# A change to a kernel

A Trainium2 kernel in raw Bass. Each change is traced through the code before it is run; then its result is given, and at the end why.

## The inputs

The reference program's inputs, by name, type and shape:

~~~text
x: float32 [4, 256, 64, 64]
L0_conv_Wq: float32 [32, 256]
L0_conv_Wk: float32 [32, 256]
L0_conv_Wv: float32 [256, 256]
L0_conv_Wo: float32 [256, 256]
L0_conv_gamma: float32 [1]
L1_conv_mag_w: float32 [256, 256]
L1_conv_mag_b: float32 [256]
L1_conv_phase_w: float32 [512, 512]
L1_conv_phase_b: float32 [512]
L1_conv_mag_gamma: float32 [256]
L1_conv_mag_beta: float32 [256]
L1_conv_mag_mean: float32 [256]
L1_conv_mag_var: float32 [256]
L1_conv_phase_gamma: float32 [512]
L1_conv_phase_beta: float32 [512]
L1_conv_phase_mean: float32 [512]
L1_conv_phase_var: float32 [512]
L1_conv_alpha: float32 [1]
~~~

## The kernel

This version passes the check below. Parts that the changes do not touch are left out, as marked.

~~~python
import concourse.bass as bass
from concourse import mybir
from contextlib import ExitStack
B, C, HW = 4, 256, 64 * 64
DQK = 32
CT = C // 128
CH = 512
NCH = HW // CH
MT = HW // 128
SUB = CH // 128
ALL = B * NCH
ROWS, WID = CH // 64, 64
LOWN = CH // 4
SCALE = DQK ** -0.5
EPS = 1e-5
SHIFT = 9.0
# ... lines 17 to 35 stand in the diff
class Plan:
    def __init__(self, steps, before=None):
        self.numbered, self.number = {}, {}
        for t, tasks in sorted(steps.items()):
            self.numbered[t] = [(len(self.number) + i, task) for i, task in enumerate(tasks)]
            self.number.update({task: n for n, task in self.numbered[t]})
        self.uses = len(self.number) // 2
        assert len(self.number) % 2 == 0
        kind, turns = before or (None, 0)
        self.first = kind.first + turns if kind else 0
        self.start = kind.start + kind.uses * turns if kind else 0
def steps_with_maxima(steps, negmax_after=1):
    left = list(MAXIMA)
    t = 3
    while left:
        for _ in range(2 if t in DOUBLE else 1):
            j, m = left.pop(0)
            assert m not in TURNED or t > LOW_AT[slot_of(j, m)]
            steps.setdefault(t, []).append(("max", j, m))
# ... lines 55 to 61 stand in the diff
FINAL = Plan({4: [("y", 0)], 5: [("y", 1)], 19: [("low", 0)], 20: [("low", 1)], 21: [("high", 0)], 23: [("high", 1)]},
             before=(LAST, NCH - 1))
TAIL = Plan({0: [("y", 0), ("y", 1), ("low", 0), ("low", 1), ("high", 0), ("high", 1)]}, before=(FINAL, 1))
MAXIMA_BY_KEYS = [(j, m) for m in range(NCH) for j in range(SUB)]
FIRST = [("wu", 0), ("wu", 1)] + [("max",) + jm for jm in MAXIMA_BY_KEYS] + [("negmax",)]
def attention_conv(nc, x, wqk, wv, wo, phase_w, mag_w, params, gamma, alpha, out, q_dram):
    f32, f32r, f16 = mybir.dt.float32, mybir.dt.float32r, mybir.dt.float16
    ALU, ACT, AX = mybir.AluOpType, mybir.ActivationFunctionType, mybir.AxisListType
    ds = bass.ds
    x_v = x.rearrange("b (t p) (k n) -> b k p t n", p=128, n=CH)
    out_v = out.rearrange("b (t p) (k n) -> b k p t n", p=128, n=CH)
    ctx = ExitStack()
    with ctx:
        def sb(name, shape, dt=f32):
            return ctx.enter_context(nc.sbuf_tensor(name, shape, dt))
        def sem(name):
            return ctx.enter_context(nc.semaphore(name))
        kst = sb("kst", [128, 2 * HW], f32r)
        uh_flat, ul_flat = sb("uh", [128, MT * UW], f16), sb("ul", [128, MT * C], f16)
        uh = uh_flat[:, :].rearrange("p (m n) -> p m n", n=UW)
        ul = ul_flat[:, :].rearrange("p (m n) -> p m n", n=C)
        uh_next_flat, ul_next_flat = sb("uh_next", [128, SUB * UW], f16), sb("ul_next", [128, SUB * C], f16)
        uh_next = uh_next_flat[:, :].rearrange("p (m n) -> p m n", n=UW)
        ul_next = ul_next_flat[:, :].rearrange("p (m n) -> p m n", n=C)
        uh_dram = nc.dram_tensor("uh_scratch", (NCH, 128, SUB * UW), f16, kind="Internal").ap()
        ul_dram = nc.dram_tensor("ul_scratch", (NCH, 128, SUB * C), f16, kind="Internal").ap()
        saved = sb("saved", [128, NK, CH])
        pq = sb("pq", [128, RING, 2, CH], f16)
        pt = sb("pt", [128, RING, 2 * SUB, 128], f16)
        wkq = [sb(f"wkq{i}", [128, CT, 4 * DQK], f32r) for i in range(2)]
        wu = [sb(f"wu{i}", [128, CT, C], f32r) for i in range(2)]
        wp = [sb(f"wp{i}", [128, 2 * CT, C], f32r) for i in range(2)]
        wm = [sb(f"wm{i}", [128, CT, C], f32r) for i in range(2)]
        ident = sb("ident", [128, 128])
        par = sb("par", [128, 5, 2, CT])
        var = sb("var", [128, 2, CT])
        half = sb("half", [128, 2, CT])
        spare = sb("spare", [128, 10])
        quarter = sb("quarter", [128, 1])
        rstd = sb("rstd", [128, 2, CT])
        bnA = sb("bnA", [128, 2, CT])
        bnB = sb("bnB", [128, 2, CT])
        al1 = sb("al1", [128, 1])
        gam = sb("gam", [128, 1])
        losel = sb("losel", [128, 1])
        amax = sb("amax", [128, 2, NCH])
        bnd = sb("bnd", [128, 1 + CT])
        bndall = sb("bndall", [128, 1 + CT])
        bndspare = sb("bndspare", [128, 1])
        prod = sb("prod", [128, 1])
        uscale = [sb(f"uscale{i}", [128, 1]) for i in range(2)]
        ogain = sb("ogain", [128, B])
# ... lines 114 to 118 left out
        pmax = sb("pmax", [128, SUB, NCH])
        nmax = sb("nmax", [128, SUB])
        nbias = sb("nbias", [128, SUB])
        p32 = sb("p32", [128, 2, CH])
        ph, pl = sb("ph", [128, 4, CH], f16), sb("pl", [128, 4, CH], f16)
        oraw = sb("oraw", [128, SUB, UW])
        rs = sb("rs", [128, SUB])
        y = sb("y", [128, CT, ROWS, WID])
        low = sb("low", [128, CT, LOWN])
# ... lines 128 to 145 left out
        O = [ctx.enter_context(nc.psum_tensor(f"O{i}", [128, 512], f32)) for i in range(SUB)]
        S = [ctx.enter_context(nc.psum_tensor(f"S{i}", [128, 512], f32)) for i in range(2)]
        M = [ctx.enter_context(nc.psum_tensor(f"M{i}", [128, 512], f32)) for i in range(2)]
        PK = [[O[0], O[1], O[2]], [O[3], S[0], S[1]]]
        w_loaded, conv_w_loaded, par_loaded = sem("w_loaded"), sem("conv_w_loaded"), sem("par_loaded")
        x0_loaded = [sem(f"x0_loaded{c}") for c in range(NCH)]
        scan_loaded, scanned = [sem("scan_even_loaded"), sem("scan_odd_loaded")], sem("scanned")
        xb_loaded, xr_loaded, xs_loaded = sem("xb_loaded"), sem("xr_loaded"), sem("xs_loaded")
        x_hi, x_split = [sem("even_hi"), sem("odd_hi")], [sem("even_split"), sem("odd_split")]
        qsave_ready, qsave_free, qraw_loaded, qst_ready = sem("qsave_ready"), sem("qsave_free"), sem("qraw_loaded"), sem("qst_ready")
        consts, pool_step = sem("consts"), sem("pool_step")
        conv_w_split = sem("conv_w_split")
        w_hi, conv_w_hi, w_split, wu_hi = sem("w_hi"), sem("conv_w_hi"), sem("w_split"), sem("wu_hi")
        bound, reduced, sstep, scaled, dstep = sem("bound"), sem("reduced"), sem("sstep"), sem("scaled"), sem("dstep")
        var_ready, bn_ready = sem("var_ready"), sem("bn_ready")
        proj_filled, proj_hi, proj_free = sem("proj_filled"), sem("proj_hi"), sem("proj_free")
        m_filled = [sem("m0_filled"), sem("m1_filled")]
        m_free = [sem("m0_free"), sem("m1_free")]
        q_hi, k_hi, u_hi, xs_scanned = sem("q_hi"), sem("k_hi"), sem("u_hi"), sem("xs_scanned")
        scanned0 = sem("scanned0")
        nmax_ready, nhi_ready = sem("nmax_ready"), sem("nhi_ready")
        s_filled, probs_ready, lo_ready = sem("s_filled"), sem("probs_ready"), sem("lo_ready")
        slot_probs, slot_low, turn_seen = sem("slot_probs"), sem("slot_low"), sem("turn_seen")
        turned = [sem(f"turned{i}") for i in range(RING)]
        d_weighed, k_weighed, nmax_done, bias_ready = sem("d_weighed"), sem("k_weighed"), sem("nmax_done"), sem("bias_ready")
        pe_started = sem("pe_started")
        u_stored = sem("u_stored")
        u_direct_loaded, u_turned_loaded = sem("u_direct_loaded"), sem("u_turned_loaded")
        o02_out, o13_out, rs_step, on_ready = sem("o02_out"), sem("o13_out"), sem("rs_step"), sem("on_ready")
        pairs_ready, low_ready, high_ready = sem("pairs_ready"), sem("low_ready"), sem("high_ready")
        hh_ready, conv_in = sem("hh_ready"), sem("conv_in")
        zneg_ready = sem("zneg_ready")
        prelu_ready, out_ready, out_stored = sem("prelu_ready"), sem("out_ready"), sem("out_stored")
        low4_ready, rstd_ready, banks_set, pmax_reduced = sem("low4_ready"), sem("rstd_ready"), sem("banks_set"), sem("pmax_reduced")
        FB = (len(FIRST) + 1) // 2, len(FIRST) // 2
        def use(plan, g, n):
            return plan.uses * g + (FB[n % 2] + plan.start - plan.uses * plan.first + n // 2)
        def emptied(eng, plan, g, *tasks):
            for task in tasks:
                n = plan.number[task]
                eng.wait_ge(m_free[n % 2], use(plan, g, n) + 1)
        def kind_of(plan, kind):
            return [task for task in plan.number if task[0] == kind]
        def turns(eng, turn, before_image=None, before_last=None, image_start=None, image_end=None):
            begin, inner = (1 if image_start else 0), (NCH - 1 if image_end else NCH)
            with eng.Fori(0, B // 2 - 1) as pair_i:
                for parity in range(2):
                    if before_image:
                        before_image(pair_i * 2 + parity, parity)
                    if image_start:
                        image_start(pair_i * 2 + parity, pair_i * (2 * NCH) + parity * NCH, parity, scans=True)
                    with eng.Fori(begin, inner) as c:
                        turn(pair_i * (2 * NCH) + parity * NCH + c, parity, c, FULL, scans=True)
                    if image_end:
                        image_end(pair_i * (2 * NCH) + parity * NCH + inner, parity, inner, scans=True)
            if before_image:
                before_image(B - 2, 0)
            if image_start:
                image_start(B - 2, (B - 2) * NCH, 0, scans=False)
            with eng.Fori(begin, inner) as c:
                turn((B - 2) * NCH + c, 0, c, FULL, scans=False)
            if image_end:
                image_end((B - 2) * NCH + inner, 0, inner, scans=False)
            if before_last:
                before_last()
            with eng.Fori(0, NCH - 1) as c:
                turn((B - 1) * NCH + c, 1, c, LAST, scans=False)
# ... lines 213 to 218 left out
        def split_frequencies(eng, ops, plan, g):
            emptied(eng, plan, g, ("y", 1))
# ... lines 221 to 229 left out
            ops.tensor_tensor(low[:, :, :].rearrange("p t n -> p (t n)"),
# ... lines 231 to 233 left out
            for t in range(CT):
                for r in range(2):
                    ins = ops.tensor_tensor(rows(high, t, r), rows(y, t, r), spread(low, t), ALU.subtract)
            ins.then_inc(high_ready, 1)
        def low_conv_in(eng, ops, g):
# ... lines 239 to 244 left out
            ops.tensor_tensor(ll[:, :, :], low[:, :, :], lh[:, :, :].bitcast(f32), ALU.subtract).then_inc(conv_in, 1)
        block = ctx.enter_context(nc.Block())
        @block.sync
        def _(sp):
# ... lines 249 to 275 left out
                    sp.wait_ge(scanned, c + 1)
                    sp.dma_start(scan_x[c % 2], x_v[1, c + 2]).then_inc(scan_loaded[c % 2], 16)
            sp.wait_ge(qsave_free, 16 * (NCH + 1))
            sp.wait_ge(qst_ready, 1)
            fetch_q(1)
            sp.wait_ge(scanned, NCH)
            sp.dma_start(xr[:, :, :], x_v[B - 1, NCH - 1]).then_inc(xr_loaded, 16)
            def turn_slot(g, k):
                sp.wait_ge(slot_low, NK * g + k + 1)
                sp.wait_ge(k_weighed, NK * g + k + 1)
                sp.sem_inc(turn_seen, 1)
                sp.dma_start_transpose(pt[:, k % RING, :, :], pq[:, k % RING, :, :].rearrange("p v n -> p (v n)"))\
                    .then_inc(turned[k % RING], 16)
            def load_u(m, filled):
# ... lines 290 to 296 stand in the diff
                load_u(m, u_turned_loaded)
            def turn(g, parity, c, plan, scans, ends_image=False):
                slot = c if isinstance(c, int) else ds(c, 1)
                flat = (lambda dram: dram[slot]) if isinstance(c, int) else (lambda dram: dram[slot].rearrange("k q n -> (k q) n"))
                if plan is FULL:
                    sp.wait_ge(x_split[0], EVEN_FIRST + g)
                    gk = (g + 1 + NCH) % ALL
                    sp.dma_start(xb[:, :, :], x_v[ds(gk // NCH, 1), ds(gk % NCH, 1)]).then_inc(xb_loaded, 16)
                    sp.wait_ge(qsave_ready, NCH + g + 1)
                    sp.dma_start(flat(q_dram), qsave[96:128, :]).then_inc(qsave_free, 16)
                turn_slot(g, 0)
                if plan is not FINAL:
                    sp.wait_ge(qst_ready, g + 2)
                    if plan is FULL:
# ... lines 311 to 320 stand in the diff
                    gs = (g + 2 * NCH) % ALL
                    sp.dma_start(xr[:, :, :], x_v[ds(gs // NCH, 1), ds(gs % NCH, 1)]).then_inc(xs_loaded, 16)
# ... lines 323 to 337 stand in the diff
                turn_slot(g, 8)
                if ends_image:
                    load_direct_u(g, 2)
                turn_slot(g, 9)
                turn_slot(g, 10)
                if ends_image:
                    load_turned_u(g, TURNED[1])
                turn_slot(g, 11)
                if scans:
                    sp.wait_ge(xs_scanned, g + 2)
                    sp.dma_start(xr[:, :, :], x_v[ds(g // NCH, 1), ds(g % NCH, 1)]).then_inc(xr_loaded, 16)
                turn_slot(g, 12)
                turn_slot(g, 13)
                if ends_image:
                    load_direct_u(g, 3)
                turn_slot(g, 14)
# ... lines 354 to 361 stand in the diff
            sp.dma_start(out_v[B - 1, NCH - 2], z[:, :, :]).then_inc(out_stored, 16)
            for o in range(CT):
                sp.wait_ge(out_ready, ALL + 2 + o)
                sp.dma_start(out_v[B - 1, NCH - 1][:, o], z[:, o, :]).then_inc(out_stored, 16)
            sp.wait_ge(out_stored, 16 * (ALL + 2 + CT))
            sp.wait_ge(xb_loaded, 16 * (1 + ALL - NCH))
            sp.wait_ge(xs_loaded, 16 * (ALL - 2 * NCH))
            for i in range(RING):
                sp.wait_ge(turned[i], 16 * (1 + NK // RING * ALL))
            sp.wait_ge(u_stored, 32 * (1 + ALL - NCH))
            sp.wait_ge(u_direct_loaded, 16 + 128 * (B - 1))
            sp.wait_ge(u_turned_loaded, 16 + 128 * (B - 1))
            sp.wait_ge(xr_loaded, 16 * (1 + ALL))
            sp.wait_ge(qraw_loaded, 16 * 3 * (1 + ALL))
            sp.wait_ge(qsave_free, 16 * (1 + ALL))
        @block.tensor
        def _(pe):
            def wide(bank, stat, mov, last=None):
                products = [(a, b) for pa, pb in ((0, 0), (0, 1), (1, 0)) for a, b in zip(stat[pa], mov[pb])]
                for i, (a, b) in enumerate(products):
                    ins = nc.tensor.matmul(bank, a, b, start=(i == 0), stop=(i == len(products) - 1))
                return ins
            def project_kq(bank, xs):
                return wide(bank[:, :], [[wkq[v][:, t, :] for t in range(CT)] for v in range(2)],
                            [[xs[v][:, t, :] for t in range(CT)] for v in range(2)])
# ... lines 387 to 392 left out
            def transposed(bank, h):
                for j in range(SUB):
                    ins = nc.tensor.transpose(bank[:, j * 128:(j + 1) * 128], oraw[:, j, h * 128:(h + 1) * 128], ident[:, :])
                return ins
            def low_conv(bank, *tiles):
                for i, o in enumerate(tiles):
# ... lines 399 to 410 left out
            def negmax_rows(bank):
                for j in range(SUB):
# ... lines 413 to 422 left out
            nc.tensor.transpose(O[0][:, 0:128], ident[:, :], ident[:, :]).then_inc(pe_started, 1)
# ... lines 424 to 426 left out
            def first_max(m, j):
                n = 2 + j
                pe.wait_ge(m_free[n % 2], SUB // 2 * m + n // 2)
# ... lines 430 to 451 left out
            for m in (NCH - 2, NCH - 1):
                for j in range(SUB):
# ... lines 454 to 460 left out
            def scores(g, parity, i):
                if i >= LEAD:
                    pe.wait_ge(probs_ready, ND * g + i - 1)
                at = parity * HW + i * 128
                nc.tensor.matmul(S[i % 2][:, :], kst[:, at:at + 128], qcur[:, :],
                                 start=True, stop=True).then_inc(s_filled, 1)
            def tasks(g, plan, keys_next, t):
                for n, task in plan.numbered.get(t, []):
# ... lines 469 to 471 left out
                    if kind in ("kq", "u"):
                        pe.wait_ge(x_split[0], EVEN_FIRST + g)
                        ins = project_kq(bank, (xbh, xbl)) if kind == "kq" else project_u(bank, (xbh, xbl), task[1])
# ... lines 475 to 477 left out
                    elif kind == "low":
# ... lines 479 to 481 left out
                        ins = high_conv(bank, task[1])
                    elif kind == "max":
                        _, j, m = task
                        if (j, m) == MAXIMA[0]:
                            pe.wait_ge(qst_ready, g + 2)
                            if plan is FULL:
                                emptied(pe, plan, g, ("kq",))
                        ins = max_scores(bank, j, ds(keys_next + m * CH, CH))
                    else:
                        pe.wait_ge(nmax_ready, g + 2)
                        ins = negmax_rows(bank)
                    ins.then_inc(m_filled[n % 2], 1)
            def weigh_tile(g, i):
                if i == 0:
                    pe.wait_ge(u_direct_loaded, 128 * (g // NCH) + 16)
                pe.wait_ge(lo_ready, ND * g + i + 1)
                for j in range(SUB):
                    if i == 0:
                        pe.wait_ge((o02_out, o13_out)[j % 2], 2 * g + j // 2 + 1)
# ... lines 501 to 513 stand in the diff
                    nc.tensor.matmul(O[j][:, 0:C], pt[:, k % RING, i, :], ul[:, t, :], start=False, stop=False)
                    ins = nc.tensor.matmul(O[j][:, 0:UW], pt[:, k % RING, SUB + i, :], uh[:, t, :],
                                           start=False, stop=(ends and i == SUB - 1))
                ins.then_inc(k_weighed, 1)
            def first_scores(g, parity, plan):
                pe.wait_ge(m_free[1], use(plan, g, 1))
                for t in range(LEAD):
                    scores(g, parity, t)
            def turn(g, parity, c, plan, scans):
                keys_next = pe.snap(((c + (parity * NCH + 1)) // NCH) % 2 * HW) if plan is not FINAL else None
                if plan is FULL:
                    first_scores(g, parity, plan)
                for t, (kind, i) in enumerate(UNITS):
                    if t == 0:
                        tasks(g, plan, keys_next, t)
                    if kind == "d" and i + LEAD < ND:
                        scores(g, parity, i + LEAD)
                    if t > 0:
                        tasks(g, plan, keys_next, t)
                    if t == MT - 1 and plan is LAST:
                        pe.wait_ge(m_free[1], use(plan, g + 1, 1))
                        pe.wait_ge(probs_ready, ND * g + ND)
                        for n in range(LEAD):
                            scores(g + 1, parity, n)
# ... lines 538 to 541 left out
            turns(pe, turn, before_last=lambda: first_scores((B - 1) * NCH, 1, LAST))
            for n, task in TAIL.numbered[0]:
# ... lines 544 to 547 left out
                elif task[0] == "low":
# ... lines 549 to 554 left out
        def _(act):
# ... lines 556 to 568 left out
            def take_projections(i, s, first=False):
                filled = 6 * i + 3 * s
                act.wait_ge(proj_filled, filled + 1)
# ... lines 572 to 576 left out
                for hf in range(2):
                    act.wait_ge(proj_filled, filled + 2 + hf)
                    nc.scalar.activation(uh[:, ds((2 * i + s) * SUB + 2 * hf, 2), 0:C],
# ... lines 580 to 588 left out
            act.wait_ge(qraw_loaded, 16 * 3)
            nc.scalar.activation(qst[0:96, :], qraw[0:96, :], ACT.Copy).then_inc(q_hi, 1)
            with act.Fori(1, NCH // 2 - 1) as i:
                for s, hi in FIRST_HI:
                    take_projections(i, s)
                    nc.scalar.activation(hi, x0[s][:, ds(i + 1, 1)].rearrange("p i t n -> p (i t) n"), ACT.Copy).then_inc(x_hi[s], 1)
            take_projections(NCH // 2 - 1, 0)
            act.wait_ge(xb_loaded, 16)
            nc.scalar.activation(xbh[:, :, :], xb[:, :, :], ACT.Copy).then_inc(x_hi[0], 1)
            take_projections(NCH // 2 - 1, 1)
            act.wait_ge(conv_w_split, CT)
# ... lines 600 to 612 stand in the diff
                nc.scalar.activation(p32[:, i % 2, :], S[i % 2][:, :], ACT.Exp, scale=SCALE).then_inc(probs_ready, 1)
            def slot_probabilities(g, k):
                if k == 0:
                    act.wait_ge(bias_ready, g + 1)
                act.wait_ge(turned[k % RING], 16 * (NK // RING * g + k // RING + 1))
                bias = nbias[:, k % SUB:k % SUB + 1]
                nc.scalar.activation(pq[:, k % RING, 0, :], saved[:, k, :], ACT.Exp, scale=SCALE, bias=bias)
                nc.scalar.activation(saved[:, k, :], saved[:, k, :], ACT.Exp, scale=SCALE, bias=bias).then_inc(slot_probs, 1)
            def take(bank, task, g, parity, c):
                kind = task[0]
                if kind == "kq":
                    nc.scalar.activation(kst[0:96, ds(c * CH + (1 - parity) * HW, CH)], bank[0:96, :], ACT.Copy).then_inc(k_hi, 1)
                    act.wait_ge(qsave_free, 16 * (NCH + g + 1))
                    nc.scalar.activation(qsave[96:128, :], bank[96:128, :], ACT.Copy).then_inc(qsave_ready, 1)
# ... lines 627 to 633 stand in the diff
            def norm_low(bank, g, tiles, free):
                act.wait_ge(out_ready, g + 1)
                for i, o in enumerate(tiles):
                    ins = nc.scalar.activation(zlow[:, o, :], bank[:, i * LOWN:(i + 1) * LOWN], ACT.Identity,
                                               scale=bnA[:, 0, o:o + 1], bias=bnB[:, 0, o:o + 1])
                ins.then_inc(free, 1)
            def norm_high(bank, g, o, free):
                act.wait_ge(out_stored, 16 * g + 32)
                nc.scalar.activation(z[:, o, :], bank[:, :], ACT.Identity, scale=bnA[:, 1, o:o + 1],
                                     bias=bnB[:, 1, o:o + 1]).then_inc(free, 1)
            def round_conv(g):
                act.wait_ge(high_ready, g + 2)
                nc.scalar.activation(hh[:, :, 1:ROWS + 1, :], high[:, :, :, :], ACT.Copy)
# ... lines 647 to 652 stand in the diff
                if plan is not FULL:
                    copy_out(g, 0)
                copy_out(g, 2)
                probabilities(g, 1)
                for t, (unit, i) in enumerate(UNITS):
                    if t > 0 and unit == "d" and i + LEAD < ND:
                        probabilities(g, i + LEAD)
                    for k in range(NK):
                        if EXP_AT[k] == t:
                            slot_probabilities(g, k)
                    for n, task in plan.numbered.get(t, []):
                        bank = M[n % 2]
                        if task[0] in ("kq", "u", "low", "high"):
                            act.wait_ge(m_filled[n % 2], use(plan, g, n) + 1)
                        if task[0] == "low":
# ... lines 668 to 670 left out
                        else:
                            take(bank, task, g, parity, c)
                    if t == 0:
                        probabilities(g, LEAD)
                    if t == 0 and plan is not FINAL:
# ... lines 676 to 678 left out
                    if t == ROUND_X and plan is FULL:
                        act.wait_ge(xb_loaded, (g + 2) * 16)
                        nc.scalar.activation(xbh[:, :, :], xb[:, :, :], ACT.Copy).then_inc(x_hi[0], 1)
                    if t == ROUND_CONV:
# ... lines 683 to 687 left out
            for n, task in TAIL.numbered[0]:
                if task[0] != "y":
                    act.wait_ge(m_filled[n % 2], use(TAIL, ALL, n) + 1)
                    if task[0] == "low":
                        norm_low(M[n % 2], ALL, task[1:], m_free[n % 2])
                    else:
                        norm_high(M[n % 2], ALL, task[1], m_free[n % 2])
        @block.vector
        def _(dve):
            chain = [0]
            def done(ins):
                chain[0] += 1
                ins.then_inc(dstep, 1)
                dve.wait_ge(dstep, chain[0])
            nc.vector.memset(half[:, :, :], -0.5).then_inc(on_ready, 1)
            nc.vector.memset(quarter[:, :], 0.25).then_inc(out_stored, 16)
            nc.vector.memset(uh[:, :, C:C + 1], 1.0).then_inc(qsave_free, 16)
# ... lines 705 to 710 stand in the diff
            nc.vector.memset(spare[:, 5:6], 0.0).then_inc(u_direct_loaded, 16)
            nc.vector.memset(spare[:, 4:5], 0.0).then_inc(u_turned_loaded, 16)
            dve.wait_ge(consts, 1)
            done(nc.vector.tensor_tensor(prod[:, :], ident[:, 96:97], ident[:, 97:98], ALU.add))
            nc.vector.tensor_scalar(kst[96:128, :], ident[96:128, 0:1].to_broadcast([32, 2 * HW]), 0.0,
                                    prod[96:128, 0:1], ALU.mult, ALU.add)
            done(nc.vector.tensor_scalar(losel[:, :], ident[:, 96:97], 1.0, None, ALU.subtract))
            dve.wait_ge(w_hi, 4)
            for s in range(4):
                src = slice(DQK, 2 * DQK) if s < 3 else slice(0, DQK)
                cols = slice(s * DQK, (s + 1) * DQK)
                nc.vector.tensor_tensor(wkq[1][:, :, cols], wraw_qk[:, :, src], wkq[0][:, :, cols].bitcast(f32),
                                        ALU.subtract).then_inc(w_split, 1)
            for n in range(CT):
                dve.wait_ge(wu_hi, n + 1)
                nc.vector.tensor_reduce(bnd[:, 1 + n:2 + n], M[n][:, 0:C], AX.X, ALU.max, apply_absolute_value=True)
# ... lines 727 to 731 left out
            def bound_x(parity):
                nc.vector.tensor_reduce(bnd[:, 0:1], amax[:, parity, :], AX.X, ALU.max).then_inc(bound, 1)
            def find_scale(image, parity):
                dve.wait_ge(reduced, image + 1)
                nc.vector.tensor_tensor(prod[:, :], bndall[:, 1:2], bndall[:, 2:3], ALU.max).then_inc(sstep, 1)
                dve.wait_ge(sstep, 3 * image + 1)
                nc.vector.tensor_tensor(prod[:, :], prod[:, :], bndall[:, 0:1], ALU.mult).then_inc(sstep, 1)
                dve.wait_ge(sstep, 3 * image + 2)
                nc.vector.tensor_scalar(prod[:, :], prod[:, :], C / 2.0 ** 15, 1e-30, ALU.mult, ALU.max).then_inc(sstep, 1)
                dve.wait_ge(sstep, 3 * image + 3)
                gain = ogain[:, ds(image, 1)]
                nc.vector.tensor_tensor(gain, prod[:, :], gam[:, :], ALU.mult)
                nc.vector.reciprocal(uscale[parity][:, :], prod[:, :]).then_inc(scaled, 1)
# ... lines 745 to 750 left out
            find_scale(0, 0)
            def take_projection(i, s, step):
# ... lines 753 to 756 left out
                else:
                    tiles = ds((2 * i + s) * SUB + 2 * (step - 1), 2)
                    nc.vector.scalar_tensor_tensor(ul[:, tiles, :], PK[s][step][:, :].rearrange("p (m n) -> p m n", n=C),
                                                   uscale[0][:, 0:1], uh[:, tiles, 0:C], ALU.mult, ALU.subtract)\
# ... lines 761 to 785 left out
            def first_max(m, j):
                n = 2 + j
                dve.wait_ge(m_filled[n % 2], SUB // 2 * m + n // 2 + 1)
                if isinstance(m, int) and m in TURNED:
# ... lines 790 to 819 left out
            for j in range(SUB):
                ins = nc.vector.memset(O[j][:, C:C + 1], 1.0)
            ins.then_inc(banks_set, 1)
            for m in (NCH - 2, NCH - 1):
                for j in range(SUB):
                    first_max(m, j)
            n = len(FIRST) - 1
            dve.wait_ge(m_free[(n - 1) % 2], (n - 1) // 2 + 1)
            maxima(1)
            dve.wait_ge(m_filled[n % 2], n // 2 + 1)
            nc.vector.tensor_copy(nhi[96:128, :], M[n % 2][96:128, :]).then_inc(nhi_ready, 1)
            start_q()
# ... lines 832 to 838 stand in the diff
                dve.wait_ge(o13_out, 2 * g + 2)
                nc.vector.reciprocal(rs[:, :], oraw[:, :, C]).then_inc(rs_step, 1)
                dve.wait_ge(rs_step, 2 * g + 1)
                gain = ogain[:, ds((g + (ALL - 1)) % ALL // NCH, 1)]
                nc.vector.tensor_tensor(rs[:, :], rs[:, :], gain.to_broadcast([128, SUB]), ALU.mult).then_inc(rs_step, 1)
                dve.wait_ge(rs_step, 2 * g + 2)
                for j in range(SUB):
                    ins = nc.vector.tensor_scalar(oraw[:, j, 0:C], oraw[:, j, 0:C], rs[:, j:j + 1], None, ALU.mult)
                ins.then_inc(on_ready, 1)
            def low_probabilities(g, i):
                dve.wait_ge(probs_ready, ND * g + i + 1)
                nc.vector.tensor_tensor(pl[:, i % 4, :], p32[:, i % 2, :], ph[:, i % 4, :], ALU.subtract).then_inc(lo_ready, 1)
            def slot_low_probabilities(g, k):
                dve.wait_ge(slot_probs, NK * g + k + 1)
                nc.vector.tensor_tensor(pq[:, k % RING, 1, :], saved[:, k, :], pq[:, k % RING, 0, :],
                                        ALU.subtract).then_inc(slot_low, 1)
# ... lines 855 to 860 left out
            def negative_parts(plan, g):
                emptied(dve, plan, g, *kind_of(plan, "low"))
                nc.vector.tensor_scalar(zlneg[:, :, :], zlow[:, :, :], 0.0, al1[:, 0:1], ALU.min, ALU.mult)
                emptied(dve, plan, g, *kind_of(plan, "high"))
                nc.vector.tensor_scalar(zneg[:, :, :], z[:, :, :], 0.0, al1[:, 0:1], ALU.min, ALU.mult).then_inc(zneg_ready, 1)
            def take(n, task, g, parity, c, plan):
                kind, bank, free = task[0], M[n % 2], m_free[n % 2]
                if kind == "kq":
                    dve.wait_ge(k_hi, g + 1)
                    dve.wait_ge(qsave_ready, NCH + g + 1)
                    keys = kst[32:64, ds(c * CH + (1 - parity) * HW, CH)]
                    nc.vector.tensor_tensor(keys, bank[32:64, :], keys.bitcast(f32), ALU.subtract).then_inc(free, 1)
                elif kind == "u":
                    dve.wait_ge(u_hi, 2 * g + 1 + task[1])
                    tiles = slice(2 * task[1], 2 * task[1] + 2)
                    nc.vector.scalar_tensor_tensor(ul_next[:, tiles, :], bank[:, :].rearrange("p (m n) -> p m n", n=C),
                                                   uscale[1 - parity][:, 0:1], uh_next[:, tiles, 0:C], ALU.mult, ALU.subtract)\
                        .then_inc(free, 1)
                elif kind in ("y", "max", "negmax"):
# ... lines 880 to 882 left out
                    elif kind == "max":
                        if task[2] in TURNED:
                            dve.wait_ge(slot_low, NK * g + slot_of(*task[1:]) + 1)
                            saved_max(bank, task[1], task[2], free)
                        else:
                            partial_max(bank, task[1], task[2], free)
                        if task[1:] == MAXIMA[-1]:
                            emptied(dve, plan, g, task)
                            maxima(g + 2)
                    else:
                        nc.vector.tensor_copy(nhi[96:128, :], bank[96:128, :]).then_inc(nhi_ready, 1)
# ... lines 894 to 899 stand in the diff
                copy_out(g, 3)
                if plan is FULL:
                    low_probabilities(g, 0)
                for t in range(MT):
                    if t == MT - 2 and plan is LAST:
                        finish_chunk(g)
                    if t + 1 < MT and UNITS[t + 1][0] == "d":
# ... lines 907 to 916 stand in the diff
                    for n, task in plan.numbered.get(t, []):
                        take(n, task, g, parity, c, plan)
                    for k in range(NK):
                        if LOW_AT[k] == t:
                            slot_low_probabilities(g, k)
                    if t == NEGATIVE:
                        negative_parts(plan, g)
                    if t == QUERIES and plan is not FINAL:
                        dve.wait_ge(s_filled, ND * g + ND)
                        start_q()
                if plan is FULL:
                    finish_chunk(g)
            def before_image(image, parity):
                dve.wait_ge(xs_scanned, image * NCH + 1)
                bound_x(1 - parity)
            turns(dve, turn, before_image,
                  image_start=lambda image, g, parity, scans: turn(g, parity, 0, FULL, scans, scale_of=image))
# ... lines 934 to 942 left out
            emptied(dve, TAIL, ALL, *kind_of(TAIL, "low"))
# ... lines 944 to 946 left out
            for o in range(CT):
                emptied(dve, TAIL, ALL, ("high", o))
# ... lines 949 to 957 left out
        def _(pool):
# ... lines 959 to 962 left out
            nc.gpsimd.memset(spare[:, 1:2], 0.0).then_inc(high_ready, 1)
# ... lines 964 to 1004 left out
            def turn(g, parity, c, plan, scans):
                split_frequencies(pool, nc.gpsimd, plan, g)
                if plan is FULL:
# ... lines 1008 to 1010 left out
            turns(pool, turn, lambda image, parity: reduce_bound(image + 1))
def kernel(**inputs):
# ... lines 1013 to 1017 left out
    laid = {
        "x": a["x"].reshape(B, C, HW),
# ... lines 1020 to 1034 left out
    args.append(nc.dram_tensor("out_y", (B, C, HW), mybir.dt.float32, kind="ExternalOutput").ap())
# ... lines 1036 to 1038 left out
    return r.results[0]["out_y"].reshape(B, C, 64, 64)
~~~

## The check

Each version is built for the chip and then run in the instruction-level simulator with its race detector on. The run must end, and the outputs must be finite and agree with the reference within bounds. A version can fail by a data race, a semaphore race, a deadlock, NaN or inf, wrong values, a read of memory that it has not written, or a refusal by the build. The simulator fills memory that was never written with NaN and refuses most reads of bytes that still belong to an earlier tile.

## Change 1, to the kernel above

~~~diff
--- before.py
+++ after.py
@@ -17,19 +17,14 @@
 EVEN_FIRST = NCH // 2 + 1
 UW = C + 1
 LEAD = 2
-ROUND_X, ROUND_CONV, SCAN, NEGATIVE, QUERIES, RESCALE = 10, 14, 20, 26, 27, 4
+ROUND_X, ROUND_CONV, SCAN, NEGATIVE, QUERIES = 9, 14, 20, 26, 27
 DOUBLE = (11, 13, 15, 16, 18, 25)
 ND, NK = MT // 2, MT // 2
 TURNED = range(NCH // 2, NCH)
 RING = 4
-RISE = 6
-UNITS = [("d", i) for i in range(RISE)]
-for i in range(ND - RISE):
-    UNITS += [("k", i), ("d", RISE + i)]
-UNITS += [("k", k) for k in range(ND - RISE, NK)]
-AT = {unit: t for t, unit in enumerate(UNITS)}
-EXP_AT = [AT["k", k] - 5 for k in range(NK)]
-LOW_AT = [AT["k", k] - (3 if k < ND - RISE else 4) for k in range(NK)]
+UNITS = [unit for i in range(ND) for unit in (("d", i), ("k", i))]
+EXP_AT = [2 * k - 4 for k in range(NK)]
+LOW_AT = [min(2 * k - 2, MT - 5) for k in range(NK)]
 MAXIMA = [(j, m) for j in range(SUB) for m in range(NCH) if m not in TURNED] + [(j, m) for m in TURNED for j in range(SUB)]
 def slot_of(j, m):
     return (m - TURNED[0]) * SUB + j
@@ -55,7 +50,7 @@
         t += 1
     steps[t - 1 + negmax_after] = [("negmax",)]
     return steps
-FULL = Plan(steps_with_maxima({0: [("kq",)], 7: [("u", 0)], 8: [("u", 1)], 5: [("y", 0)], 6: [("y", 1)], 20: [("low", 0)],
+FULL = Plan(steps_with_maxima({0: [("kq",), ("u", 0)], 2: [("u", 1)], 5: [("y", 0)], 6: [("y", 1)], 20: [("low", 0)],
                                21: [("low", 1)], 22: [("high", 0)], 24: [("high", 1)]}, negmax_after=2))
 LAST = Plan(steps_with_maxima({4: [("y", 0)], 5: [("y", 1)], 20: [("low", 0, 1)], 22: [("high", 0)], 24: [("high", 1)]}),
             before=(FULL, ALL - NCH))
@@ -290,7 +285,7 @@
                 sp.dma_start(uh_flat[:, m * SUB * UW:(m + 1) * SUB * UW], uh_dram[m]).then_inc(filled, 16)
                 sp.dma_start(ul_flat[:, m * SUB * C:(m + 1) * SUB * C], ul_dram[m]).then_inc(filled, 16)
             def load_direct_u(g, m):
-                sp.wait_ge(d_weighed, ND * g + SUB * (m + 1))
+                sp.wait_ge(d_weighed, ND * g + ND + SUB * (m + 1))
                 load_u(m, u_direct_loaded)
             def load_turned_u(g, m):
                 sp.wait_ge(k_weighed, NK * g + slot_of(SUB - 1, m) + 1 + RING)
@@ -311,10 +306,18 @@
                         sp.wait_ge(qsave_free, 16 * (NCH + g + 2))
                     fetch_q((c + 2) % NCH if isinstance(c, int) else ds((c + 2) % NCH, 1))
                 turn_slot(g, 1)
+                if plan is FULL:
+                    emptied(sp, plan, g, ("u", 1))
+                    sp.dma_start(flat(uh_dram), uh_next_flat[:, :]).then_inc(u_stored, 16)
+                    sp.dma_start(flat(ul_dram), ul_next_flat[:, :]).then_inc(u_stored, 16)
                 sp.wait_ge(out_ready, g + 1)
                 gp = (g + (ALL - 2)) % ALL
                 sp.dma_start(out_v[ds(gp // NCH, 1), ds(gp % NCH, 1)], z[:, :, :]).then_inc(out_stored, 16)
                 turn_slot(g, 2)
+                if ends_image:
+                    sp.wait_ge(u_stored, 32 * g + 64)
+                    sp.sem_inc(turn_seen, 1)
+                    load_direct_u(g, 0)
                 turn_slot(g, 3)
                 emptied(sp, plan, g, ("y", 1))
                 if scans:
@@ -323,15 +326,10 @@
                 else:
                     sp.dma_start(xr[:, :, :], x_v[ds(g // NCH, 1), ds(g % NCH, 1)]).then_inc(xr_loaded, 16)
                 turn_slot(g, 4)
+                if ends_image:
+                    load_direct_u(g, 1)
                 turn_slot(g, 5)
-                if plan is FULL:
-                    emptied(sp, plan, g, ("u", 1))
-                    sp.dma_start(flat(uh_dram), uh_next_flat[:, :]).then_inc(u_stored, 16)
-                    sp.dma_start(flat(ul_dram), ul_next_flat[:, :]).then_inc(u_stored, 16)
                 turn_slot(g, 6)
-                if ends_image:
-                    load_direct_u(g, 0)
-                    load_direct_u(g, 1)
                 if ends_image:
                     load_turned_u(g, TURNED[0])
                 turn_slot(g, 7)
@@ -354,8 +352,6 @@
                 turn_slot(g, 15)
                 if ends_image:
                     load_turned_u(g, TURNED[2])
-                    sp.wait_ge(u_stored, 32 * g + 64)
-                    sp.sem_inc(turn_seen, 1)
                     load_turned_u(g, TURNED[3])
             turns(sp, turn, image_end=lambda g, parity, c, scans: turn(g, parity, c, FULL, scans, ends_image=True))
             sp.wait_ge(out_ready, ALL + 1)
@@ -501,13 +497,14 @@
                     q = slice(j * 128, (j + 1) * 128)
                     nc.tensor.matmul(O[j][:, 0:UW], ph[:, i % 4, q], uh[:, i, :], start=(i == 0), stop=False)
                     nc.tensor.matmul(O[j][:, 0:C], ph[:, i % 4, q], ul[:, i, :], start=False, stop=False)
-                    ins = nc.tensor.matmul(O[j][:, 0:UW], pl[:, i % 4, q], uh[:, i, :], start=False, stop=False)
+                    ins = nc.tensor.matmul(O[j][:, 0:UW], pl[:, i % 4, q], uh[:, i, :],
+                                           start=False, stop=(i == ND - 1 and j < SUB - 1))
                 ins.then_inc(d_weighed, 1)
             def weigh_slot(g, k):
                 if k == 0:
                     pe.wait_ge(u_turned_loaded, 128 * (g // NCH) + 16)
                 pe.wait_ge(turned[k % RING], 16 * (NK // RING * g + k // RING + 2))
-                j, ends = k % SUB, k >= NK - SUB
+                j, ends = k % SUB, k == NK - 1
                 for i in range(SUB):
                     t = SUB * TURNED[k // SUB] + i
                     nc.tensor.matmul(O[j][:, 0:UW], pt[:, k % RING, i, :], uh[:, t, :], start=False, stop=False)
@@ -600,13 +597,13 @@
             act.wait_ge(bn_ready, 1)
             act.wait_ge(banks_set, 1)
             def copy_out(g, j):
-                act.wait_ge(k_weighed, NK * g + RING - SUB + j + 1)
+                act.wait_ge(d_weighed, ND * g + ND)
                 act.wait_ge(high_ready, g + 1)
                 nc.scalar.activation(oraw[:, j, :], O[j][:, 0:UW], ACT.Copy).then_inc(o02_out, 1)
             def probabilities(g, i):
                 act.wait_ge(s_filled, ND * g + i + 1)
                 if i >= 4:
-                    act.wait_ge(d_weighed, ND * g + i - 3)
+                    act.wait_ge(d_weighed, ND * g + ND + i - 3)
                 nc.scalar.activation(ph[:, i % 4, :], S[i % 2][:, :], ACT.Exp, scale=SCALE)
                 if i >= 2:
                     act.wait_ge(lo_ready, ND * g + i - 1)
@@ -627,7 +624,7 @@
                 elif kind == "u":
                     if task[1] == 0:
                         act.wait_ge(scaled, g // NCH + 2)
-                        act.wait_ge(u_stored, 32 * g + 32)
+                    act.wait_ge(u_stored, 32 * g + 32)
                     nc.scalar.activation(uh_next[:, 2 * task[1]:2 * task[1] + 2, 0:C],
                                          bank[:, :].rearrange("p (m n) -> p m n", n=C),
                                          ACT.Copy, scale=uscale[1 - parity][:, 0:1]).then_inc(u_hi, 1)
@@ -647,6 +644,9 @@
                 nc.scalar.activation(hh[:, :, 0, :], high[:, :, ROWS - 1, :], ACT.Copy)
                 nc.scalar.activation(lh[:, :, :], low[:, :, :], ACT.Copy).then_inc(hh_ready, 1)
             def turn(g, parity, c, plan, scans):
+                for k in range(NK):
+                    if EXP_AT[k] < 0:
+                        slot_probabilities(g, k)
                 if plan is FULL:
                     copy_out(g, 0)
                 probabilities(g, 0)
@@ -705,6 +705,7 @@
             nc.vector.memset(uh_next[:, :, C:C + 1], 1.0).then_inc(u_stored, 32)
             nc.vector.memset(ogain[:, :], 1.0).then_inc(xs_scanned, 1)
             nc.vector.memset(spare[:, 2:3], 0.0).then_inc(proj_free, 4)
+            nc.vector.memset(spare[:, 0:1], 0.0).then_inc(d_weighed, ND)
             nc.vector.memset(spare[:, 3:4], 0.0).then_inc(k_weighed, RING)
             for i in range(RING):
                 nc.vector.memset(spare[:, 6 + i:7 + i], 0.0).then_inc(turned[i], 16)
@@ -832,7 +833,10 @@
             finish_q(M[n % 2], 1, m_free[n % 2])
             dve.wait_ge(scanned, NCH)
             def copy_out(g, j):
-                dve.wait_ge(k_weighed, NK * g + RING - SUB + j + 1)
+                if j < SUB - 1:
+                    dve.wait_ge(d_weighed, ND * g + ND)
+                else:
+                    dve.wait_ge(k_weighed, NK * g + RING)
                 nc.vector.tensor_copy(oraw[:, j, :], O[j][:, 0:UW]).then_inc(o13_out, 1)
             def normalise(g):
                 dve.wait_ge(o02_out, 2 * g + 2)
@@ -894,6 +898,9 @@
             def finish_chunk(g):
                 finish_q(M[1], g + 2, m_free[1])
             def turn(g, parity, c, plan, scans, scale_of=None):
+                for k in range(NK):
+                    if LOW_AT[k] < 0:
+                        slot_low_probabilities(g, k)
                 if plan is not FULL:
                     low_probabilities(g, 0)
                 copy_out(g, 1)
@@ -907,10 +914,10 @@
                         low_probabilities(g, UNITS[t + 1][1])
                     if t == (0 if plan is FULL else 1):
                         normalise(g)
+                    if t == 0 and scale_of is not None:
+                        find_scale(scale_of + 1, 1 - parity)
                     if t == 1 and plan is not FINAL:
                         low_q(g + 2)
-                    if t == RESCALE and scale_of is not None:
-                        find_scale(scale_of + 1, 1 - parity)
                     if t == SCAN and scans:
                         dve.wait_ge(xs_loaded, (g + 1) * 16)
                         scan(amax[:, parity, ds(c, 1)], xr[:, :, :], xs_scanned)
~~~

### Trace

1. The hunks, in order.
- Constants: `ROUND_X` 10→9, `RESCALE` removed. `UNITS` becomes d0,k0,d1,k1,…, so d i stands at t=2i and k k at t=2k+1. `EXP_AT[k]=2k-4`, `LOW_AT[k]=min(2k-2,27)`.
- `FULL`: u0 moves to t=0 and u1 to t=2. This changes the task numbers and the M bank parity.
- `load_direct_u`: the `d_weighed` wait gains `+ND`.
- sp: the stores to `uh_dram`/`ul_dram` move after `turn_slot(g, 1)`. The `u_stored` wait and the direct loads 0 and 1 move earlier.
- pe: the `stop` flags on `O[j]` change.
- act: `copy_out` waits on `d_weighed`, the `probabilities` wait gains `+ND`, the `u_stored` wait applies to both u tasks, and slots with `EXP_AT<0` run at the start of the turn.
- dve: new seed `d_weighed` += ND through `spare[:, 0:1]`. `copy_out` waits are split by j, slots with `LOW_AT<0` run at the start of the turn, and `find_scale` moves to t=0.

2. Build assertions. NK=16, MT=32. Maxima start at t=3 and the first 16 are not turned. Single ones at t=3..10 give 8, then t=11 (2) gives 10, t=12 11, t=13 13, t=14 14, t=15 16. Turned slots follow: t=16 slots 0 and 1, t=17 slot 2, t=18 slots 3 and 4, t=19..24 slots 5..10, t=25 slots 11 and 12, t=26 slot 13, t=27 slot 14, t=28 slot 15. `LOW_AT` is 18 for slot 10 (<24), 20 and 22 for slots 11 and 12 (<25), 24 for slot 13 (<26), 26 for slot 14 (<27), 27 for slot 15 (<28). The assert holds. FULL has 1+2+2+2+2+32+1=42 tasks, even and unchanged. negmax is number 41, on M[1].

3. `d_weighed` with the seed. After tile i of chunk g the count is 16+16g+i+1. `copy_out` waits for 16g+16, which is all d tiles of chunk g-1; at g=0 the seed meets it. `probabilities` waits for 16g+16+i-3, so tile i-4 is done before `ph[:, i%4]` is overwritten. `load_direct_u` waits for 16g+16+4(m+1), so tiles 4m..4m+3 have been read. All three counts agree with the seed.

4. Does `copy_out` read a bank still being accumulated? Slot k writes `O[k % 4]`. The closing order is d12,k12,d13,k13,d14,k14,d15,k15. The last writers of O0..O2 are k12..k14 and then d15. The Trainium skill, page "TensorE: Matmul & The Clock Gate", states that matmuls complete in program order, so the increment on d15 covers them. k15 writes only O3, and `copy_out(g, 3)` waits on `k_weighed >= 16g+4`, which is the seed 4 plus 16 slots per earlier chunk. The `stop` flags match these last writers. pe's `start=True` at d0 waits on `o02_out`/`o13_out`, unchanged.

5. Early slot exponentials. At the start of the turn act runs slots 0 and 1, waiting on `bias_ready >= g+1` and `turned[k] >= 16(4g+1)`, the previous chunk's transposes of slots 12 and 13. Both come from chunk g-1. dve then runs slot 0 low (`LOW_AT[0]=-2`) and slot 1 low at t=0. `turn_slot(g,k)` waits on `k_weighed >= 16g+k+1`, which is slot k-4 weighed. pe needs slot 0 at t=1.

6. Slot 15. `EXP_AT[15]=26` and its low is at t=27. act waits for the transpose of slot 11, which needs low 11 (t=20) and slot 7 weighed (t=15). `turn_slot(15)` needs slot 11 weighed at t=23, and pe uses slot 15 at t=31. No cycle forms here.

7. Scale against u0 at the start of an image. act at t=0 takes u0 behind `act.wait_ge(scaled, g // NCH + 2)`. At g=0 this is 2, and it is given by dve's `find_scale(1, …)`.
- dve order before it: low slot 0, `copy_out(1)`, `copy_out(3)`, `low_probabilities(g,0)`, then at t=0 no d unit follows (`UNITS[1]` is k0), then `normalise(g)`, then `find_scale`, then the takes.
- `normalise` needs `o02_out >= 2g+2`, and act's `copy_out(0)` and `copy_out(2)` precede its t loop.
- `find_scale` needs `reduced`, which pool gives in its `before_image` after dve's `bound_x`.
- So `scaled` arrives before dve's kq take, and the hunk placed it ahead of the takes.

8. `low_probabilities` placement. dve runs tile `UNITS[t+1][1]` at odd t: tile 1 at t=1, tile 2 at t=3. act runs `probabilities(g, LEAD)` at t=0 after the tasks, and it waits on `lo_ready >= 16g+1`, which is tile 0 and already issued. Its `s_filled` wait needs `scores(2)`. On pe at t=0 the order is kq, u0, `scores(2)`, `weigh_tile(0)`. u0 is n=1 on M[1], freed by `finish_q` of the previous chunk, the wait already in `first_scores`. At t=2 act runs tile 3, which waits on `lo_ready >= 16g+2`, tile 1 at dve t=1. dve t=0 takes kq and u0, and act issues both before it. u1 (n=2, M[0]) at t=2 needs dve's kq take. These waits resolve.

9. sp order: `turn_slot(0)`, the `qst_ready >= g+2` wait with `fetch_q`, `turn_slot(1)`, `emptied(u1)`, the stores, `out_ready`, `turn_slot(2)`.
- pe needs `turn_slot(1)` at t=3. Does `qst_ready >= g+2` arrive without pe passing t=3? The `low_q(g + 2)` call is at dve t=1. Its body is left out; pe's wait on the same count at t=3 (first max) fits this placement.
- `low_q` follows `low_probabilities(g,1)` and act's q rounding at t=0.
- u1 is freed at dve t=2, well before slot 2 is needed at t=5.
- At image end `load_direct_u(g,0)` waits for d3 (t=6) and precedes `turn_slot(3)`, which is needed at t=7. d3 needs act's t=2 and dve's t=5, and neither needs slot 3. dve's t=5 take of y0 comes after low tile 3.
- `emptied(y1)` is at t=6. `load_direct_u(1)` waits for d7 (t=14) but precedes `turn_slot(5)`, and pe needs slot 5 at unit k5, t=11.

10. Following that wait at g=7, the first `ends_image` turn (FULL).
- sp: `turn_slot(7,4)`, then `load_direct_u(7,1)` waits on `d_weighed >= 112+16+8 = 136`. That needs tiles 0..7 of chunk 7 weighed.
- pe order: d5 (t=10), k5 (t=11), d6, k6, d7 (t=14). At k5 `weigh_slot` waits on `turned[1] >= 16*(28+1+2) = 496`.
- `turned[1]` holds the seed 16, plus 7·4·16=448, plus slot 1 of chunk 7, which is 480. The value 496 needs `turn_slot(7,5)`, which sp issues after the blocked load.
- `d_weighed` stands at 16+112+6=134, short of 136. pe waits on sp and sp waits on pe.
- In the passing code `RISE=6` put d7 at t=9, after only k0 and k1, and the loads followed `turn_slot(6)`, so this cycle is new.

11. Other image-end loads. `load_direct_u(0)` closed in step 9. `load_direct_u(2)` needs d11 before `turn_slot(9)`, while k9 (t=19) precedes d11 (t=22), which is the same kind of cycle but met later.

12. Races before g=7.
- `uh_next` writes wait on `u_stored >= 32g+32`, the stores of chunk g-1. The stores wait for u1 to be emptied on dve, which follows u0 there.
- `xbh` rounding at t=9 comes after act has seen `m_filled` for u1 at t=2.
- `uscale[1-parity]` is rewritten after the earlier takes, whose stores and frees were already observed.
- `spare[:, 0:1]` has no other printed writer; pool writes `spare[:, 1:2]`.
- At the start of the turn act overwrites `saved[:,0]` only after `bias_ready`, which follows the maxima.

13. Weighing. No race is shown by the printed lines in chunks 0 to 6. The cycle of step 10 is certain on every schedule at g=7: sp holds at `d_weighed >= 136` and pe at `turned[1] >= 496`. The run is expected to hang at the end of the first image.

Verdict before the run: it deadlocks (chance of passing: 2 in 100).

### Result

The version deadlocked.

~~~text
DeadlockException: Deadlock detected!
simulate(): machine quiescent with 42 timeline(s) still parked — deadlock:
  core 0 I-1831: parked on SemWait { wait: SyncWait { sync_type: semaphore, id: 160, ant_name: Some("turned1"), wait_mode: sem_ge_reg, wait_value: None, wait_reg: Some("PE_tmp_1788") }, receive_overhead_ns: 29 }
  core 0 I-354: parked on SemWait { wait: SyncWait { sync_type: semaphore, id: 163, ant_name: Some("d_weighed"), wait_mode: sem_ge_imm, wait_value: Some(136), wait_reg: None }, receive_overhead_ns: 0 }
  core 0 I-5460: parked on SemWait { wait: SyncWait { sync_type: semaphore, id: 153, ant_name: Some("s_filled"), wait_mode: sem_ge_reg, wait_value: None, wait_reg: Some("Activation_tmp_5456") }, receive_overhead_ns: 4 }
  core 0 I-7298: parked on SemWait { wait: SyncWait { sync_type: semaphore, id: 143, ant_name: Some("m1_filled"), wait_mode: sem_ge_reg, wait_value: None, wait_reg: Some("DVE_tmp_7281") }, receive_overhead_ns: 7 }
  core 0 I-
~~~

## Trying a fix

Step 10 found it: `turned1` is pe's wait for slot 5, and `d_weighed` 136 is `load_direct_u(7, 1)`. Each direct load `m` must follow `turn_slot(g, 4 * m + 2)` and may precede the next. Loads 2 and 3 repeat the slip. The printed message is cut.

~~~diff
--- before.py
+++ after.py
@@ -327,17 +327,15 @@
                     sp.dma_start(xr[:, :, :], x_v[ds(g // NCH, 1), ds(g % NCH, 1)]).then_inc(xr_loaded, 16)
                 turn_slot(g, 4)
-                if ends_image:
-                    load_direct_u(g, 1)
                 turn_slot(g, 5)
                 turn_slot(g, 6)
                 if ends_image:
+                    load_direct_u(g, 1)
                     load_turned_u(g, TURNED[0])
                 turn_slot(g, 7)
                 turn_slot(g, 8)
-                if ends_image:
-                    load_direct_u(g, 2)
                 turn_slot(g, 9)
                 turn_slot(g, 10)
                 if ends_image:
+                    load_direct_u(g, 2)
                     load_turned_u(g, TURNED[1])
                 turn_slot(g, 11)
@@ -347,7 +345,7 @@
                 turn_slot(g, 12)
                 turn_slot(g, 13)
+                turn_slot(g, 14)
                 if ends_image:
                     load_direct_u(g, 3)
-                turn_slot(g, 14)
                 turn_slot(g, 15)
                 if ends_image:
~~~

Tiles 7, 11 and 15 stand at t=14, 22 and 30, right after slots 6, 10 and 14, whose transposes are now issued before the matching load waits. Slots 7, 11 and 15 come later on pe, so all three waits can be met. Thresholds and increment totals stay as they are. The risk is what the first hang hid: the earlier `find_scale` at g=8, and the `LAST` and `FINAL` turns, partly in left-out lines. Chance of passing: 82 in 100.

The patched version passed the check.

The run confirms that moving the three loads removes the wait cycles and that no second fault shows in the later turns; the patched version was not run on a chip. It cures the fault. It gives up the earlier place of `load_direct_u(g, 1)`. In the slot-10 block, `load_turned_u(g, TURNED[1])`, ready after k7 at t=15, stands behind the wait for d11 at t=22, as it did before the fix; the two could be swapped (not run). No run tested the moves of loads 2 and 3 alone.

## Why change 1 failed

The rule comes from the code: sp issues in program order, so a wait on `d_weighed` may stand only behind every `turn_slot` that pe needs before that tile. With the new `UNITS`, k(4m+2) is the last slot before tile 4m+3. Before the change `RISE = 6` put d7 at t=9, ahead of k5, and the load followed `turn_slot(g, 6)`.

A chip would hang too (not run): the Trainium skill, "Debugging Trainium Hangs", names unsatisfiable semaphore waits as a cause of hangs.

The trace in hindsight. Steps 10 and 11 decided it and hold. For load 2, step 11 names k9, but k10 at t=21 also precedes d11 at t=22, so a place between `turn_slot(g, 9)` and `turn_slot(g, 10)` would still hang (not run). Step 11 did not examine `load_direct_u(g, 3)` before `turn_slot(g, 14)`, a third cycle: k14 at t=29 precedes d15 at t=30. Steps 5 and 12 rested on the left-out increment of `bias_ready`, step 7 on pool's `reduce_bound`, and step 9 on the body of `low_q`. The passing run of the patched version shows that none of these blocks the simulator run.

To carry over. When a change reorders the units of work on the tensor engine, take each wait in the DMA-issuing engine's program and find the new step at which it is met. Check that no DMA issued behind that wait is needed, by the tensor engine itself or by another engine whose work must come first, before the wait can be met, including in branches taken only at the end of an image.
